# A change to a kernel

A Trainium2 kernel in raw Bass for eight cores. Each change is traced through the code before it is run; then its result is given, and at the end why.

## The kernel

This version passes the check below. Parts that the changes do not touch are left out, as marked.

~~~python
from contextlib import ExitStack, contextmanager
import concourse.bass as bass
from concourse import mybir
F32 = mybir.dt.float32
F32R = mybir.dt.float32r
BF16 = mybir.dt.bfloat16
ALU = mybir.AluOpType
ACT = mybir.ActivationFunctionType
AX = mybir.AxisListType
P = 128
D = 128
B, S = 2, 1024
CORES = 8
SHARE = CORES // B
OWN = S // SHARE
OC = OWN // P
H = 16
BANK = 512
CB = BANK // P
CH = S // P
NB = S // BANK
# ... lines 22 to 28 stand in the diff
FC = F // P
HS = 64
XP = S // H
NP = OWN // XP
EPS = 1e-5
BIG = 1e30
class Phase:
    def __init__(self, nc, tag):
        self.nc, self.tag, self.buffers, self.semaphores = nc, tag, ExitStack(), []
    def sb(self, name, shape, dt=F32):
        return self.buffers.enter_context(self.nc.sbuf_tensor(f"{self.tag}_{name}", shape, dt))
    def sem(self, name):
        self.semaphores.append(self.nc.alloc_semaphore(name=f"{self.tag}_{name}"))
        return self.semaphores[-1]
    @contextmanager
    def block(self):
# ... lines 45 to 49 left out
class Banks:
    def __init__(self, ph, tensors):
        self.full = [ph.sem(f"bank{i}_full") for i in range(len(tensors))]
        self.free = [ph.sem(f"bank{i}_free") for i in range(len(tensors))]
        self.tensors = tensors
    def place(self, n):
        return n % len(self.tensors), n // len(self.tensors)
    def claim(self, pe, place):
        b, i = place
        if i:
            pe.wait_ge(self.free[b], i)
        return self.tensors[b]
    def filled(self, eng, place):
        b, i = place
        eng.wait_ge(self.full[b], i + 1)
        return self.tensors[b]
    def read(self, eng, place):
        b, i = place
        eng.wait_ge(self.free[b], i + 1)
class Kept:
    def __init__(self, nc, stack):
        def sb(name, shape, dt=F32):
            return stack.enter_context(nc.sbuf_tensor(name, shape, dt))
# ... lines 73 to 80 left out
        self.identr = sb("identr", [P, P], F32R)
# ... lines 82 to 89 left out
    def keep_warm(self, pe, times, cols=BANK, bank=7):
        for _ in range(times):
            pe.matmul(self.bank(bank)[:, 0:cols], self.maskq[:, 0:P], self.maskq[:, 0:cols], start=True, stop=True)
    def fill(self, pe, times, w):
        for _ in range(times):
# ... lines 95 to 97 left out
class HeadBuffers:
    def __init__(self, nc, stack, later):
        def sb(name, shape, dt=F32):
            return stack.enter_context(nc.sbuf_tensor(name, shape, dt))
        self.X = later.w1[:, 0:CB, :].rearrange("p e (c d) -> p (e c) d", d=D)
        self.XT = later.w1[:, CB:, :].rearrange("p e f -> p (e f)")
        self.qp = sb("qp", [P, G, S], F32R)
        self.hw = [sb(f"hw{i}", [P, 4, P]) for i in range(2)]
        self.hb = [sb(f"hb{i}", [P, 2]) for i in range(2)]
        self.vb = [sb(f"vb{i}", [P, D]) for i in range(2)]
        self.bo = sb("bo", [P, D])
        self.ob = sb("ob", [P, 1])
        self.own = sb("own_sb", [P, SHARE])
# ... lines 111 to 120 stand in the diff
        self.rr = sb("rr", [P, BANK], F32R)
        self.sel = sb("sel_sb", [P, P], F32R)
        self.ctc = sb("ctc", [P, S])
class Load:
    def __init__(self, K, hb, t):
        self.K, self.hb, self.t = K, hb, t
    def place(self, ph):
        self.mf = ph.sb("mask", [P, P])
        self.s_id, self.s_w, self.s_m, self.s_pick, self.s_zero, self.s_clear, self.s_small = (ph.sem(x) for x in (
            "identity", "weights", "masks", "rounded_constants", "zeros", "mask_cleared", "constants"))
        self.s_x = [ph.sem(f"x{n}") for n in range(NB)]
        self.s_t, self.s_xt = ph.sem("transposed"), ph.sem("transposes_out")
    def sync(self, sp):
        K, hb, t = self.K, self.hb, self.t
        xv = t["x"].rearrange("(c p) d -> p c d", p=P)
        sp.dma_start(hb.X[:, 0:CB, :], xv[:, 0:CB, :]).then_inc(self.s_x[0], 16)
        sp.dma_start(K.ident[:], t["ident"]).then_inc(self.s_id, 16)
        sp.dma_start(hb.X[:, CB:, :], xv[:, CB:, :]).then_inc(self.s_x[1], 16)
        for dst, src in [(hb.hw[0][:], t["hw0"]), (hb.hb[0][:], t["hb0"]), (hb.vb[0][:], t["vb0"].partition_broadcast(P))]:
            sp.dma_start(dst, src).then_inc(self.s_w, 16)
        sp.dma_start(self.mf[:], t["mask"]).then_inc(self.s_m, 16)
        small = [(hb.onerow[:], t["onerow"]), (hb.rows[:], t["rows"]), (hb.sums[:], t["sums"]), (hb.pack[:], t["pack"])]
        for dst, src in small:
            sp.dma_start(dst, src).then_inc(self.s_small, 16)
        sp.wait_ge(self.s_small, 16 * len(small))
    def gpsimd(self, pool):
        pool.memset(self.hb.v[:], 0.0).then_inc(self.s_zero, 1)
        pool.wait_ge(self.s_zero, 1)
        pool.memset(self.hb.v[:].rearrange("p c g (j r) -> p (c g j) r", r=32)[:, :, ONE:ONE + 1], 1.0)
        t, rounded = self.t, [(self.hb.pick, "pick"), (self.K.identr, "ident"), (self.hb.sel, "sel")]
        for dst, name in rounded:
            pool.dma_start(dst[:], t[name]).then_inc(self.s_pick, 16)
        K, hb = self.K, self.hb
# ... lines 154 to 156 left out
        pool.wait_ge(self.s_clear, 1)
        pool.tensor_copy(K.maskq[:, BANK - P:], self.mf[:])
        pool.wait_ge(self.s_pick, 16 * len(rounded))
    def vector(self, dve):
        K, hb = self.K, self.hb
# ... lines 162 to 167 stand in the diff
    def tensor(self, pe):
        K, hb = self.K, self.hb
        pe.wait_ge(self.s_clear, 1)
        K.keep_warm(pe, 7, BANK - P)
        pe.wait_ge(self.s_id, 16)
        for n in range(NB):
# ... lines 174 to 178 left out
def project_phase(nc, K, hb, tag, layer, queries, load=None):
    ph = Phase(nc, tag)
    banks = Banks(ph, [K.bank(i) for i in range(6)])
    s_hi = ph.sem("hi_made")
    nq = queries.shape[1]
    width = min(BANK, nq)
    units = [(0, BANK * n, BANK) for n in range(NB)] + [(1, a, width) for a in range(0, nq, width)] + \
            [(2, BANK * n, BANK) for n in range(NB)]
    if load:
        load.place(ph)
        units.sort(key=lambda u: u[1])
    weights, bias, vb = hb.hw[layer], hb.hb[layer], hb.vb[layer]
    rounded = [sum(kind < 2 for kind, _, _ in units[:n + 1]) for n in range(len(units))]
    with ph.block() as block:
# ... lines 193 to 198 stand in the diff
                load.tensor(pe)
            for n, (kind, a, cols) in enumerate(units):
                w = banks.claim(pe, banks.place(n))
                if load:
                    pe.wait_ge(load.s_xt, a // BANK + 1)
                if kind < 2:
                    last = pe.matmul(w[:, 0:cols], weights[:, kind, :], (queries if kind else hb.XT)[:, a:a + cols],
                                     start=True, stop=True)
                else:
                    for c in range(CB):
                        last = pe.matmul(w[:, P * c:P * c + P], hb.XT[:, a + P * c:a + P * c + P],
                                         weights[:, kind, :], start=True, stop=True)
                last.then_inc(banks.full[n % 6], 1)
        @block.scalar
        def _(act):
            if load:
                act.wait_ge(load.s_clear, 1)
                act.activation(K.table[:, 0:1], K.maskq[:, 0:1], ACT.Identity)
                act.wait_ge(load.s_w, 48)
            for n, (kind, a, cols) in enumerate(units):
                if kind < 2:
                    w = banks.filled(act, banks.place(n))
                    act.activation(hb.hi[kind][:, a:a + cols], w[:, 0:cols], ACT.Identity,
                                   bias=bias[:, kind:kind + 1]).then_inc(s_hi, 1)
        @block.vector
        def _(dve):
            if load:
                load.vector(dve)
                dve.wait_ge(load.s_w, 48)
                dve.wait_ge(load.s_zero, 1)
            for n, (kind, a, cols) in enumerate(units):
                w = banks.filled(dve, banks.place(n))
                if kind < 2:
                    dve.wait_ge(s_hi, rounded[n])
                    last = dve.scalar_tensor_tensor(hb.lo[kind][:, a:a + cols], w[:, 0:cols], bias[:, kind:kind + 1],
                                                    hb.hi[kind][:, a:a + cols].bitcast(F32), ALU.add, ALU.subtract)
                else:
                    c = a // P
                    last = dve.tensor_tensor(
                        hb.v[:, c:c + CB].rearrange("p c g (j r) -> p c (g j) r", r=32)[:, :, :, 0:HD],
                        w.rearrange("p (c h r) -> p c h r", c=CB, r=HD),
                        vb[:].rearrange("p (h r) -> p h r", r=HD).unsqueeze(1).broadcast_to([P, CB, H, HD]), ALU.add)
                last.then_inc(banks.free[n % 6], 1)
class Job:
    def __init__(self, g, q0, qw, causal):
        self.g, self.q0, self.qw, self.causal = g, q0, qw, causal
        self.chunks = range((q0 + qw) // P if causal else CH)
        self.halves = range(2 if self.chunks[-1] >= CB else 1)
# ... lines 247 to 250 left out
    def first(self, c):
# ... lines 252 to 254 left out
    def at(self, c, i):
        w = self.width(c)
        return slice(i * w, i * w + w)
    def ends_diagonal(self, i):
        c, j, heads = self.tiles[i]
        return self.causal and P * c >= self.q0 and j + heads == HG
    def keys(self, c, x):
# ... lines 262 to 264 left out
def attention_steps(jobs, late):
    timed, made, last = [], set(), len(jobs) - 1
    lagging = []
    for n in range(last + 1):
        job, done = jobs[n], 0
        total = sum((HG + HG) * job.width(c) for c in job.chunks)
        for c in job.chunks:
# ... lines 272 to 276 left out
            if len(lagging) > LAG:
                timed.append((n + done / total, lagging.pop(0)))
                done += HG * job.width(c)
                if n and c == LAG - 1:
                    timed.append((n + done / total, ("out", n - 1, 0)))
    timed += [(last + 1.1, weigh) for weigh in lagging] + [(last + 1.5, ("out", last, 0))]
    for n, job in enumerate(jobs):
        count = len(job.maxima)
        timed += [(n - 1 + MAX_FROM + (MAX_TO - MAX_FROM) * (i + 0.5) / count, ("max", n, i)) for i in range(count)]
        timed.append((n - 1 + TOP_AT, ("top", n, 0)))
        for x in job.halves:
# ... lines 288 to 294 stand in the diff
            timed += [(n + at, (kind, n, 0)) for kind, at in (("sums", 1.6), ("spread", 1.7), ("pack", 1.8))]
# ... lines 296 to 309 stand in the diff
    inv = [ph.sb(f"inv{i}", [P, widest]) for i in range(2)]
    ct = [ph.sb(f"ct{i}", [P, widest]) for i in range(2)]
    dn = ph.sb("dn", [P, 2, 16])
    rd = ph.sb("rd", [P, 16])
    inverses = [ph.sb(f"inverses{i}", [P, CB * HG]) for i in range(2)]
    rh = ph.sb("rh", [P, 2, 16], F32R)
    banks = Banks(ph, [K.bank(i) for i in range(WORK)])
    tiles = [K.bank(WORK + i) for i in range(TILES)]
    o_ps = K.bank(WORK + TILES)
    s_step = ph.sem("vector_step")
    s_mx = ph.sem("half_maxima")
    s_st, s_p, s_pv, s_oe = (ph.sem(x) for x in ("scores", "exp_done", "weighed", "outputs_read"))
    s_dn, s_rd, s_rr, s_ct = (ph.sem(x) for x in (
        "denominators_spread", "reciprocals", "reciprocals_back", "context"))
# ... lines 324 to 353 stand in the diff
                    sp.dma_start(dn[:, n % 2, 0:qw // 32],
                                 oe[n % OUTPUTS][ONE::32, 0:qw].rearrange("j (a f) -> j a f", a=32)).then_inc(s_dn, 16)
                if kind == "reciprocal":
                    qw = jobs[n].qw
                    sp.wait_ge(s_rd, n + 1)
                    if n:
                        banks.read(sp, work["inverse", n - 1, 0])
                    for part in range(2):
                        sp.dma_start(rr[ONE + part::32, 0:qw].bitcast(F32).rearrange("j (a f) -> j a f", a=32),
                                     rh[:, part, 0:qw // 32].bitcast(F32)).then_inc(s_rr, 16)
                if kind == "out" and n == 0:
                    for dst, src in ahead:
                        sp.dma_start(dst, src).then_inc(s_ahead, 16)
                if kind == "inverse":
                    job = jobs[n]
                    sp.wait_ge(s_ct, n + 1)
                    for j in range(HG):
                        sp.dma_start(hb.ctc[HD * (HG * job.g + j):HD * (HG * job.g + j + 1), job.q0:job.q0 + job.qw],
                                     ct[n % 2][32 * j:32 * j + HD, 0:job.qw]).then_inc(s_ctc[n % 2], 16)
            for i in range(2):
                sp.wait_ge(s_ctc[i], 16 * HG * len(jobs[i:last - late + 1:2]))
            if ahead:
                sp.wait_ge(s_ahead, 16 * len(ahead))
# ... lines 377 to 387 stand in the diff
                    pool.wait_ge(s_p, chunk_tiles[n, c])
                    pool.affine_select(x, x, [[0, HG], [1, P]], ALU.is_ge, zero, base=0,
                                       channel_multiplier=-1).then_inc(s_sel, 1)
                if kind == "inverse":
                    job = jobs[n]
                    banks.read(pool, work[s])
                    if n >= 2:
                        pool.wait_ge(s_ctc[n % 2], 16 * HG * (n // 2))
                    pool.tensor_tensor(ct[n % 2][:, 0:job.qw], oe[n % OUTPUTS][:, 0:job.qw], inv[n % 2][:, 0:job.qw],
                                       ALU.mult).then_inc(s_ct, 1)
        @block.scalar
        def _(act):
# ... lines 400 to 423 stand in the diff
                    c, j, heads = job.tiles[i]
                    at, a, w = tile_no[n, i], job.first(c), job.width(c)
                    act.wait_ge(s_st, at + 1)
                    if chunk_no[n, c] >= RING:
                        act.wait_ge(s_pv, chunk_no[n, c] - RING + 1)
                    act.activation(pr[chunk_no[n, c] % RING][:, j:j + heads, a:a + w],
                                   tiles[at % TILES][:, 0:heads * w].rearrange("p (j q) -> p j q", q=w),
                                   ACT.Exp, scale=scale).then_inc(s_p, 1)
                if kind == "out":
                    act.wait_ge(s_pv, chunk_no[n, jobs[n].chunks[-1]] + 1)
                    if n >= OUTPUTS:
                        act.wait_ge(s_ct, n - OUTPUTS + 1)
                    act.activation(oe[n % OUTPUTS][:, 0:jobs[n].qw], o_ps[:, 0:jobs[n].qw], ACT.Copy).then_inc(s_oe, 1)
                if kind == "pack":
                    job, w = jobs[n], banks.filled(act, work[s])
                    r = slice(32 * job.g, 32 * job.g + 32)
                    act.activation(hb.ctc[r, job.q0:job.q0 + job.qw], w[r, 0:job.qw], ACT.Copy)\
                       .then_inc(banks.free[work[s][0]], 1)
                if kind == "inverse":
                    w = banks.filled(act, work[s])
                    if n >= 2:
                        act.wait_ge(s_ct, n - 1)
                    act.activation(inv[n % 2][:, 0:jobs[n].qw], w[:, 0:jobs[n].qw], ACT.Copy)\
                       .then_inc(banks.free[work[s][0]], 1)
        @block.vector
# ... lines 449 to 455 stand in the diff
                                          hb.onerow[:, j:j + 1], ALU.mult, ALU.add).then_inc(s_kd[at], 1)
                    dve.wait_ge(s_kd[at], HG)
                    dve.sem_inc(banks.free[work[s][0]], 1)
                if kind == "sums":
                    w, cols = banks.filled(dve, work[s]), HG * (jobs[n].qw // P)
                    dve.reciprocal(inverses[n % 2][:, 0:cols], w[:, 0:cols]).then_inc(banks.free[work[s][0]], 1)
                if kind == "spread":
                    w, qw = banks.filled(dve, work[s]), jobs[n].qw
                    if n - 2 > last - late:
                        banks.filled(dve, work["pack", n - 2, 0])
                    elif n >= 2:
                        dve.wait_ge(s_ctc[n % 2], 16 * HG * (n // 2))
                    dve.tensor_tensor(ct[n % 2][:, 0:qw], oe[n % OUTPUTS][:, 0:qw], w[:, 0:qw], ALU.mult)\
                       .then_inc(banks.free[work[s][0]], 1)
                if kind == "max":
                    job = jobs[n]
                    c, x, j, heads = job.maxima[i]
                    w, keys = banks.filled(dve, work[s]), job.keys(c, x)
                    mz = hb.mz[:, n % 2]
# ... lines 475 to 481 stand in the diff
                                w[:, keys * h:keys * h + keys], w[:, keys * h:keys * h + keys], K.maskq[:, BANK - keys:], -1.0, BIG,
                                ALU.add, ALU.min, dst[:, h:h + 1])
                    else:
                        last_read = dve.reduce_max(dst, w[:, 0:heads * keys].rearrange("p (j k) -> p j k", j=heads),
                                                   AX.X, negate=True)
                    last_read.then_inc(banks.free[work[s][0]], 1)
# ... lines 488 to 494 stand in the diff
                    dve.wait_ge(s_dn, 16 * (n + 1))
                    dve.reciprocal(rd[:, 0:f], dn[:, n % 2, 0:f]).then_inc(s_step, 1)
                    if n:
                        dve.wait_ge(s_rr, 32 * n)
# ... lines 499 to 501 left out
                    dve.tensor_tensor(rh[:, 1, 0:f], rd[:, 0:f], rh[:, 0, 0:f].bitcast(F32), ALU.subtract)\
                       .then_inc(s_rd, 1)
        @block.tensor
        def _(pe):
# ... lines 506 to 543 stand in the diff
                                         kpad[:, job.g, j + h, BANK * x:BANK * x + keys], start=True, stop=True)
                    last.then_inc(banks.full[work[s][0]], 1)
                if kind == "score":
                    job = jobs[n]
                    c, j, heads = job.tiles[i]
                    at, a, w = tile_no[n, i], job.first(c), job.width(c)
                    if i == 0:
                        banks.read(pe, work["top", n, 0])
                    if at >= TILES:
                        pe.wait_ge(s_p, at - TILES + 1)
# ... lines 554 to 557 left out
                if kind == "weigh":
                    job, c = jobs[n], i
                    a = job.first(c)
                    if (n, c) in selected:
                        pe.wait_ge(s_sel, selected[n, c] + 1)
# ... lines 563 to 571 left out
                if kind == "sums":
# ... lines 573 to 575 left out
                    for c in range(jobs[n].qw // P):
                        last_pass = pe.matmul(w[:, HG * c:HG * c + HG], oe[n % OUTPUTS][:, P * c:P * c + P], hb.sums[:],
                                              start=True, stop=True)
                    last_pass.then_inc(banks.full[work[s][0]], 1)
                if kind == "spread":
                    w = banks.claim(pe, work[s])
                    banks.read(pe, work["sums", n, 0])
                    for c in range(jobs[n].qw // P):
                        for j in range(HG):
                            each = inverses[n % 2][:, HG * c + j:HG * c + j + 1].broadcast_to([P, 32])
                            last_pass = pe.matmul(w[32 * j:32 * j + 32, P * c:P * c + P], each, K.ident[:],
                                                  start=True, stop=True)
                    last_pass.then_inc(banks.full[work[s][0]], 1)
                if kind == "pack":
                    w, g, qw = banks.claim(pe, work[s]), jobs[n].g, jobs[n].qw
                    banks.read(pe, work["spread", n, 0])
                    pe.matmul(w[32 * g:32 * g + 32, 0:qw], hb.pack[:], ct[n % 2][:, 0:qw], start=True,
                              stop=True).then_inc(banks.full[work[s][0]], 1)
                if kind == "inverse":
                    w = banks.claim(pe, work[s])
                    pe.wait_ge(s_rr, 32 * (n + 1))
                    pe.matmul(w[:, 0:jobs[n].qw], hb.sel[:], rr[:, 0:jobs[n].qw], start=True,
                              stop=True).then_inc(banks.full[work[s][0]], 1)
WARM = 14
def norm_phase(nc, K, tag, X, XT, add, hb=None, out=None, split=False, router=None):
    ph = Phase(nc, tag)
# ... lines 602 to 604 left out
    cols = P * cb
    bias = hb.bo[:] if add == "context" else K.pb[:]
# ... lines 607 to 613 left out
    banks = Banks(ph, [K.bank(0), K.bank(1)])
# ... lines 615 to 619 left out
    with ph.block() as block:
        @block.sync
        def _(sp):
            if out is not None:
                ov = out.rearrange("(c p) d -> p c d", p=P)
                for n in range(nb):
                    sp.wait_ge(s_x, n + 1)
                    sp.dma_start(ov[:, cb * n:cb * n + cb, :], X[:, cb * n:cb * n + cb, :]).then_inc(K.s_out, 16)
                sp.wait_ge(K.s_out, 16 * nb)
        @block.gpsimd
        def _(pool):
            for n in range(nb):
                xs = X[:, cb * n:cb * n + cb, :]
                other = xs if add == "moe" else K.acc[:] if add == "clip" else bias.unsqueeze(1).broadcast_to([P, cb, D])
                pool.tensor_tensor(z[:, n], xs, other, ALU.add).then_inc(s_z, 1)
        @block.scalar
        def _(act):
# ... lines 637 to 649 left out
            for n in range(nb):
# ... lines 651 to 653 left out
                for c in range(cb):
                    last = act.activation(X[:, cb * n + c, :], z[:, n, c, :], ACT.Identity,
                                          bias=shift[:, n % 2, c:c + 1], scale=rs[:, n % 2, c:c + 1])
# ... lines 657 to 664 left out
        def _(dve):
            steps = [0]
# ... lines 667 to 713 left out
        def _(pe):
# ... lines 715 to 743 left out
def route_phase(nc, K, hb, tag, rw):
    ph = Phase(nc, tag)
# ... lines 746 to 748 left out
    with ph.block() as block:
        @block.tensor
        def _(pe):
            pe.matmul(w, hb.hw[1][:, 3, :], hb.ctc[:, 0:OWN], start=True, stop=True).then_inc(s_y, 1)
            K.keep_warm(pe, 8)
            pe.wait_ge(s_mt, 1)
            for c in range(OC):
                pe.matmul(K.bank(6)[:, P * c:P * c + rw.shape[1]], mt[:, P * c:P * c + P], rw[:], start=True, stop=True)
        @block.scalar
        def _(act):
            act.wait_ge(s_y, 1)
            act.activation(mt[:], w, ACT.Identity, bias=hb.ob[:]).then_inc(s_mt, 1)
            act.activation(K.xh[:], w, ACT.Identity, bias=hb.ob[:]).then_inc(s_xh, 1)
        @block.vector
        def _(dve):
            dve.wait_ge(s_mt, 1)
            dve.wait_ge(s_xh, 1)
            dve.tensor_tensor(K.xl[:], mt[:], K.xh[:].bitcast(F32), ALU.subtract)
class Experts:
    def __init__(self, nc, stack, tag, experts):
        def sb(name, shape, dt=F32):
            return stack.enter_context(nc.sbuf_tensor(f"{tag}_{name}", shape, dt))
# ... lines 771 to 783 left out
def experts_phase(nc, K, ex, tag, weights, floor, plus, ahead=(), later=(), split=False):
    ph = Phase(nc, tag)
# ... lines 786 to 791 left out
    one = ph.sb("one", [P, 2, OC, E])
# ... lines 793 to 801 left out
    s_ahead = ph.sem("ahead")
# ... lines 803 to 805 left out
    with ph.block() as block:
        @block.sync
        def _(sp):
            for dst, src in ahead:
                sp.dma_start(dst, src).then_inc(s_ahead, 16)
            for dst, src in later:
                sp.dma_start(dst, src).then_inc(K.s_ex1, 16)
            if ahead:
                sp.wait_ge(s_ahead, 16 * len(ahead))
        @block.gpsimd
        def _(pool):
            pool.memset(comb[:], 0.0).then_inc(s_comb, 1)
            for e in range(0 if split else E):
                pool.wait_ge(s_wh, e + 1)
                pool.tensor_tensor(ex.w1l[:, e, :], ex.w1[:, e, :], ex.w1h[:, e, :].bitcast(F32),
                                   ALU.subtract).then_inc(s_ws, 1)
        @block.scalar
        def _(act):
            for e in range(0 if split else E):
                act.activation(ex.w1h[:, e, :], ex.w1[:, e, :], ACT.Copy).then_inc(s_wh, 1)
            K.load_table(act, ACT.Exp)
            act.wait_ge(s_e, 1)
            act.activation(pb[:], lg[:], ACT.Exp).then_inc(s_s, 1)
            K.load_table(act, ACT.Gelu, 1)
            for e in range(E):
                w = up_banks.filled(act, up_banks.place(e))
                if e >= 2:
                    act.wait_ge(s_dn, e - 1)
                for f in range(FC):
                    last = act.activation(hid[e % 2][:, f, :], w[:, OWN * f:OWN * f + OWN], ACT.Gelu,
                                          bias=ex.b1[:, e, f:f + 1])
                    if f < FC - 1:
                        last.then_inc(s_g, 1)
                last.then_inc(up_banks.free[e % 3], 1)
                if e == 1:
                    act.wait_ge(s_ct, 1)
                    act.activation(combt[:], K.bank(7)[:, 0:OWN].rearrange("p (c t) -> p c t", c=OC),
                                   ACT.Copy).then_inc(s_ctr, 1)
        @block.vector
        def _(dve):
            steps = [0]
# ... lines 847 to 920 left out
class RowWeights:
    def __init__(self, nc, stack):
        def sb(name, shape):
            return stack.enter_context(nc.sbuf_tensor(name, shape, F32))
# ... lines 925 to 935 left out
def row_steps():
    timed, lagging = [], []
# ... lines 938 to 961 left out
def rows_phase(nc, K, rw, tag, scale, spare, ex, loaded):
    ph = Phase(nc, tag)
# ... lines 964 to 970 left out
    mx = ph.sb("mx", [P, 2, CB, 2])
    mz = ph.sb("mz", [P, 2, CH, P], F32R)
    ri = ph.sb("ri", [P, BANK])
    on = [ph.sb(f"on{n}", [P, BANK]) for n in range(NP)]
    vd = [nc.dram_tensor(f"{tag}_values{i}", [P * H, HS], F32).ap() for i in range(OC)]
    banks = Banks(ph, [K.bank(i) for i in range(ROW_WORK)])
# ... lines 977 to 979 left out
    s_rnd, s_qd, s_kb = ph.sem("rounded"), ph.sem("queries_hi_twice"), ph.sem("keys_hi_twice")
    s_vd, s_v, s_mx = ph.sem("values_in_dram"), ph.sem("values_in_rows"), ph.sem("half_maxima")
    s_sel, s_wh = ph.sem("masked"), ph.sem("w1_rounded")
    s_st, s_p, s_pv, s_add, s_on = (ph.sem(x) for x in ("scores", "exp_done", "weighed", "added", "normalized"))
    steps = row_steps()
    work = {s: banks.place(n) for n, s in enumerate(s for s in steps if s[0] in ROW_WORK_STEPS)}
    TILES, UNITS = len(ROW_TILES), len(ROW_MAXIMA)
    chunk_tiles = {c: i + 1 for i, (c, _) in enumerate(ROW_TILES)}
    def heads(x, rows, h, odd):
        return x[rows, :].rearrange("p (t i) -> p i t", i=H)[:, 8 * h + odd:8 * h + 8:2, :]
    with ph.block() as block:
        @block.sync
        def _(sp):
            for kind, n, i in steps:
                if kind == "project" and i == 1:
                    sp.wait_ge(s_rnd, 8 * n + 4)
                    sp.dma_start(qa[n][HS:P, :].bitcast(F32), qa[n][0:HS, :].bitcast(F32)).then_inc(s_qd, 16)
                if kind == "project" and i == 3:
                    sp.wait_ge(s_rnd, 8 * n + 8)
                    sp.dma_start(kb[n][0:HS, :].bitcast(F32), ka[n][0:HS, :].bitcast(F32)).then_inc(s_kb, 16)
                if kind == "project" and i == 5:
                    for h in range(2):
                        banks.read(sp, work["project", n, 4 + h])
                    sp.dma_start(vd[n].rearrange("(x i) k -> x (i k)", i=H), vs[:]).then_inc(s_vd, 16)
                    sp.wait_ge(s_vd, 16 * (n + 1))
                    sp.dma_start(v[n], vd[n].rearrange("(c p) k -> p c k", p=P)).then_inc(s_v, 16)
        @block.gpsimd
        def _(pool):
            pool.memset(mz[:].bitcast(F32), 0.0).then_inc(s_const, 1)
            pool.memset(ones[:], 1.0).then_inc(s_const, 1)
            pool.wait_ge(s_const, 2)
            for i in range(OC):
                pool.memset(kb[i][HS:HS + 1, :].bitcast(F32), 1.0).then_inc(s_one, 1)
            pool.wait_ge(s_one, OC)
            zero, e = pool.to_reg(0.0), 0
            for n in range(NP):
                for c in range(CH):
                    x = (pr[c] if c else ps[n % 2])[:, 0:P]
                    pool.wait_ge(s_p, TILES * n + chunk_tiles[c])
                    pool.affine_select(x, x, [[1, P]], ALU.is_ge, zero, base=0, channel_multiplier=-1).then_inc(s_sel, 1)
                    if n and c < CH - 2 and e < ex.n:
                        if e == 0:
                            pool.wait_ge(K.s_ex1, loaded)
                        pool.tensor_copy(ex.w1h[:, e, :], ex.w1[:, e, :]).then_inc(s_wh, 1)
                        pool.wait_ge(s_wh, e + 1)
                        pool.tensor_tensor(ex.w1l[:, e, :], ex.w1[:, e, :], ex.w1h[:, e, :].bitcast(F32), ALU.subtract)
                        e += 1
        @block.scalar
        def _(act):
            K.load_table(act, ACT.Exp)
            for s in steps:
# ... lines 1031 to 1048 left out
                if kind == "score":
                    c, x = ROW_TILES[i]
                    a, b = row_tile(c, x)
                    at = TILES * n + i
# ... lines 1053 to 1058 left out
                    dst = pr[c][:, a - P * c:b - P * c] if c else ps[n % 2][:, a:b]
                    act.activation(dst, tiles[at % ROW_SCORES][:, 0:b - a], ACT.Exp, scale=scale).then_inc(s_p, 1)
        @block.vector
        def _(dve):
            dve.wait_ge(s_const, 2)
            for s in steps:
                kind, n, i = s
                if kind == "project" and ROW_PROJECTIONS[i][0] != "v":
                    what, h = ROW_PROJECTIONS[i]
                    w = banks.filled(dve, work[s])
                    hi, lo, rows = (ka, ka, slice(HS, P)) if what == "k" else (qa, qb, slice(0, HS))
# ... lines 1070 to 1075 left out
                if kind == "max":
# ... lines 1077 to 1080 left out
                    w, cols = banks.filled(dve, work[s]), min(BANK, P * (c + 1) - BANK * x)
                    dst = mx[:, n % 2, c - CB, x:x + 1] if c >= CB else mz[:, n % 2, c, HS:HS + 1]
# ... lines 1083 to 1114 left out
        def _(pe):
            for s in steps:
# ... lines 1117 to 1130 left out
                if kind == "max":
                    c, x = ROW_MAXIMA[i]
                    w, cols = banks.claim(pe, work[s]), min(BANK, P * (c + 1) - BANK * x)
# ... lines 1134 to 1156 left out
                if kind == "score":
                    c, x = ROW_TILES[i]
                    a, b = row_tile(c, x)
                    at, pair, s0 = TILES * n + i, n // 2, S * (n % 2)
# ... lines 1161 to 1164 left out
                    if at >= ROW_SCORES:
                        pe.wait_ge(s_p, at - ROW_SCORES + 1)
# ... lines 1167 to 1171 left out
                if kind == "weigh":
                    pe.wait_ge(s_sel, CH * n + i + 1)
# ... lines 1174 to 1183 left out
                if kind == "denominators":
# ... lines 1185 to 1192 left out
                    last.then_inc(banks.full[work[s][0]], 1)
                if kind == "out":
# ... lines 1195 to 1202 left out
                    last.then_inc(banks.full[work[s][0]], 1)
def build(nc, t):
    with ExitStack() as stack:
        K = Kept(nc, stack)
        ex0 = Experts(nc, stack, "ex0", E0)
        layer0 = ExitStack()
        hb = HeadBuffers(nc, layer0, ex0)
        project_phase(nc, K, hb, "project0", 0, hb.XT, Load(K, hb, t))
        small = [(hb.hw[1][:], t["hw1"]), (hb.hb[1][:], t["hb1"]), (hb.vb[1][:], t["vb1"].partition_broadcast(P)),
                 (hb.bo[:], t["bo0"].partition_broadcast(P)), (hb.ob[:], t["ob1"]), (hb.own[:], t["own"]),
                 (K.pb[:], t["pb2"].partition_broadcast(P))]
# ... lines 1214 to 1220 stand in the diff
                        ex0.loads(t, 0))
        route_phase(nc, K, hb, "route0", K.router[0][0])
        layer0.close()
        with ExitStack() as layer1:
# ... lines 1225 to 1228 left out
            with ExitStack() as moe0:
                ex0.split_buffers(nc, moe0)
                experts_phase(nc, K, ex0, "moe0", K.router[0], 0.0, 1e-8, later=second,
                              ahead=[(rw.wq[:], t["wq2"]), (rw.wk[:], t["wk2"]),
# ... lines 1233 to 1239 left out
def kernel(**inputs):
# ... lines 1241 to 1245 left out
    def head_columns(w, stride, hd):
        out = np.zeros(w.shape[:-1] + (H, HD), f32)
        out[..., :hd] = w.reshape(w.shape[:-1] + (H, stride))[..., :hd]
        return out.reshape(w.shape[:-1] + (H * HD,))
    def head_weights(wk, bk, wq, bq, wv, bv, wo, hd):
        return (np.stack([head_columns(wk, hd, hd), head_columns(wq, HD, hd), head_columns(wv, hd, hd),
                          head_columns(wo.T, hd, hd).T], axis=1),
                np.stack([head_columns(bk, hd, hd), head_columns(bq, HD, hd)], axis=1), head_columns(bv, hd, hd))
# ... lines 1254 to 1268 stand in the diff
                                 a["L0_ffn_v_b"], a["L0_ffn_o_w"][:lat], HD // 2)
    wq, wk, wv = (a[f"L1_attn_W{x}"].transpose(1, 0, 2) for x in "qkv")
# ... lines 1271 to 1278 stand in the diff
        "pack": ((rows[:, None] // 32 == np.arange(32) // HD) & (rows[:, None] % 32 == np.arange(32) % HD)).astype(f32),
        "hw0": hw0, "hb0": hb0, "vb0": vb0, "bo0": a["L0_attn_bo"],
        "hw1": hw1, "hb1": hb1, "vb1": vb1, "ob1": a["L0_ffn_o_b"].reshape(D, 1),
        "rw0": a["L0_ffn_router_w"],
        "rb0": a["L0_ffn_router_b"],
        "rank0": np.tile(np.arange(E0, 0, -1, dtype=f32), (P, 1)),
# ... lines 1285 to 1291 left out
        "rank1": np.tile(np.arange(E1, 0, -1, dtype=f32), (P, 1)),
# ... lines 1293 to 1313 left out
~~~

## The check

Each version is built for the chip and then run in the instruction-level simulator with its race detector on. The run must end, and the outputs must be finite and agree with the reference within bounds. A version can fail by a data race, a semaphore race, a deadlock, NaN or inf, wrong values, a read of memory that it has not written, or a refusal by the build. The simulator fills memory that was never written with NaN and refuses most reads of bytes that still belong to an earlier tile.

## Change 1, to the kernel above

~~~diff
--- before.py
+++ after.py
@@ -22,7 +22,7 @@
 G = 4
 HG = H // G
 HD = D // H
-MROW = 0
+MROW = 96
 ONE = HD
 E0, E1 = 8, 14
 F = 256
@@ -111,10 +111,11 @@
         self.sums = sb("sums_sb", [P, HG])
         self.pack = sb("pack_sb", [P, 32])
         self.rows = sb("rows_sb", [P, HG])
-        self.onerow = sb("onerow_sb", [P, HG + 1])
+        self.onerow = sb("onerow_sb", [P, HG])
         self.hi = [sb(f"{x}hi", [P, S], F32R) for x in "kq"]
         self.lo = [sb(f"{x}lo", [P, S], F32R) for x in "kq"]
-        self.pick = sb("pick", [P, 4, G, P], F32R)
+        self.pick = sb("pick", [P, 4, P], F32R)
+        self.kc = [sb(f"kc{i}", [P, S], F32R) for i in range(2)]
         self.kpad = sb("kpad", [P, G, HG, S], F32R)
         self.v = sb("v", [P, CH, G, P])
         self.mz = sb("mz", [P, 2, CB, P], F32R)
@@ -162,6 +163,9 @@
         dve.memset(K.maskq[:], 0.0).then_inc(self.s_clear, 1)
         dve.memset(hb.mz[:].bitcast(F32), 0.0)
         dve.memset(hb.rr[:].bitcast(F32), 0.0)
+        for i in range(2):
+            dve.memset(hb.kc[i][MROW:, :].bitcast(F32), 0.0)
+        dve.memset(hb.qp[MROW:, :, :].bitcast(F32), 0.0)
         for n in range(NB):
             dve.wait_ge(self.s_t, n + 1)
             dve.tensor_copy(hb.XT[:, BANK * n:BANK * n + BANK], K.bank(6 + n)).then_inc(self.s_xt, 1)
@@ -193,6 +197,10 @@
         if load:
             block.sync(load.sync)
             block.gpsimd(load.gpsimd)
+        else:
+            @block.gpsimd
+            def _(pool):
+                pool.memset(hb.qp[MROW:, :, 0:nq].bitcast(F32), 0.0)
         @block.tensor
         def _(pe):
             if load:
@@ -288,7 +296,8 @@
             if (job.g, x) not in made:
                 made.add((job.g, x))
                 timed.append((n - 2 + KEYS_AT + 0.1 * x, ("keys", job.g, x)))
-        timed.append((n - 2 + KEYS_AT + 0.25, ("queries", n, 0)))
+        if not job.g:
+            timed.append((n - 2 + KEYS_AT + 0.25, ("queries", 0, job.q0 // BANK)))
         if n <= last - late:
             timed += [(n + 2 + RECIPROCAL_AT, ("reciprocal", n, 0)), (n + INVERSE_AT, ("inverse", n, 0))]
         else:
@@ -296,14 +305,14 @@
     return [s for _, s in sorted(timed, key=lambda x: x[0])]
 MAX_FROM, MAX_TO, TOP_AT, KEYS_AT, RECIPROCAL_AT, INVERSE_AT = -0.3, 0.7, 0.8, 0.0, 0.1, 2.6
 LAG = 2
-WORK_STEPS = ("max", "top", "keys", "queries", "inverse", "sums", "spread", "pack")
+WORK_STEPS = ("max", "top", "inverse", "sums", "spread", "pack")
 WORK, TILES = 4, 3
 RING, OUTPUTS = 3, 4
-def attention_phase(nc, K, hb, tag, jobs, scale, late, ahead=(), clear=False):
+def attention_phase(nc, K, hb, tag, jobs, scale, late, ahead=(), first=False):
     ph = Phase(nc, tag)
     kpad, qp, v, rr = hb.kpad, hb.qp, hb.v, hb.rr
     widest = max(job.qw for job in jobs)
-    kc = [ph.sb(f"kc{i}", [P, BANK], F32R) for i in range(2)]
+    kc = hb.kc
     pr = [ph.sb(f"pr{i}", [P, HG, widest]) for i in range(RING)]
     mx = ph.sb("mx", [P, 2, CB, 2, HG])
     oe = [ph.sb(f"oe{i}", [P, widest]) for i in range(OUTPUTS)]
@@ -324,30 +333,35 @@
     s_ctc = [ph.sem(f"context_packed{i}") for i in range(2)]
     s_ahead = ph.sem("ahead")
     steps, last = attention_steps(jobs, late), len(jobs) - 1
-    work = {s: banks.place(n) for n, s in enumerate(s for s in steps if s[0] in WORK_STEPS)}
+    nq = max(job.q0 + job.qw for job in jobs)
+    picked = [s for s in steps if s[0] in ("keys", "queries") and not s[1]]
+    work = {s: banks.place(n) for n, s in enumerate(s for s in steps if s[0] in WORK_STEPS or s in picked)}
     tile_no = {s[1:]: n for n, s in enumerate(s for s in steps if s[0] == "score")}
     chunk_no = {s[1:]: n for n, s in enumerate(s for s in steps if s[0] == "weigh")}
     keys_no = {s[1:]: n for n, s in enumerate(s for s in steps if s[0] == "keys")}
     s_kd = [ph.sem(f"keys_padded{i}") for i in range(len(keys_no))]
-    DIRECT = len(jobs[0].halves)
+    s_kc, s_qd = ([ph.sem(f"{x}_strips{g}") for g in range(1, G)] for x in ("key", "query"))
     selected = {(s[1], jobs[s[1]].tiles[s[2]][0]): at for at, s in enumerate(
         s for s in steps if s[0] == "score" and jobs[s[1]].ends_diagonal(s[2]))}
-    s_sel, s_clear = ph.sem("masked"), ph.sem("planes_cleared")
+    s_sel = ph.sem("masked")
     chunk_tiles = {}
     for (n, i), at in tile_no.items():
         chunk_tiles[n, jobs[n].tiles[i][0]] = at + 1
     with ph.block() as block:
         @block.sync
         def _(sp):
+            for g in range(1, G):
+                heads = slice(32 * g, 32 * g + 32)
+                if g > 2:
+                    for x in range(NB):
+                        sp.wait_ge(s_kd[keys_no[g - 2, x]], HG)
+                for strip, part in enumerate((hb.hi, hb.lo, hb.hi)):
+                    sp.dma_start(kc[g % 2][32 * strip:32 * strip + 32, :].bitcast(F32),
+                                 part[0][heads, :].bitcast(F32)).then_inc(s_kc[g - 1], 16)
+                for strip, part in enumerate((hb.hi, hb.hi, hb.lo)):
+                    sp.dma_start(qp[32 * strip:32 * strip + 32, g, 0:nq].bitcast(F32),
+                                 part[1][heads, 0:nq].bitcast(F32)).then_inc(s_qd[g - 1], 16)
             for kind, n, i in steps:
-                if kind == "keys" and keys_no[n, i] >= DIRECT:
-                    at, a = keys_no[n, i], slice(BANK * i, BANK * i + BANK)
-                    banks.read(sp, work[kind, n, i])
-                    if clear:
-                        sp.wait_ge(s_clear, at - DIRECT + 1)
-                    for j in range(HG):
-                        r = slice(32 * j, 32 * j + 32)
-                        sp.dma_start(kpad[r, n, j, a].bitcast(F32), kc[at % 2][r, :].bitcast(F32)).then_inc(s_kd[at], 16)
                 if kind == "out" and n <= last - late:
                     qw = jobs[n].qw
                     sp.wait_ge(s_oe, n + 1)
@@ -377,11 +391,14 @@
         @block.gpsimd
         def _(pool):
             zero = pool.to_reg(0.0)
-            if clear:
-                for g, x in [k for k in keys_no if keys_no[k] >= DIRECT]:
-                    pool.memset(kpad[:, g, :, BANK * x:BANK * x + BANK].bitcast(F32), 0.0).then_inc(s_clear, 1)
             for s in steps:
                 kind, n, i = s
+                if kind == "keys" and n:
+                    a = slice(BANK * i, BANK * i + BANK)
+                    pool.wait_ge(s_kc[n - 1], 16 * 3)
+                    for j in range(HG):
+                        pool.tensor_scalar(kpad[:, n, j, a], kc[n % 2][:, a].bitcast(F32), hb.rows[:, j:j + 1],
+                                           hb.onerow[:, j:j + 1], ALU.mult, ALU.add).then_inc(s_kd[keys_no[n, i]], 1)
                 if kind == "score" and jobs[n].ends_diagonal(i):
                     c = jobs[n].tiles[i][0]
                     x = pr[chunk_no[n, c] % RING][:, :, jobs[n].first(c):jobs[n].first(c) + P]
@@ -400,24 +417,19 @@
             K.load_table(act, ACT.Exp)
             for s in steps:
                 kind, n, i = s
-                if kind == "keys":
-                    at = keys_no[n, i]
-                    if at == 0:
-                        w = banks.filled(act, work[s])
-                        for j in range(HG):
-                            act.activation(kpad[:, n, j, BANK * i:BANK * i + BANK], w, ACT.Identity,
-                                           bias=hb.onerow[:, j:j + 1], scale=hb.rows[:, j:j + 1]).then_inc(s_kd[at], 1)
-                        act.wait_ge(s_kd[at], HG)
-                        act.sem_inc(banks.free[work[s][0]], 1)
-                    elif at >= DIRECT:
-                        w = banks.filled(act, work[s])
-                        if at >= DIRECT + 2:
-                            act.wait_ge(s_kd[at - 2], 16 * HG)
-                        act.activation(kc[at % 2][:], w, ACT.Identity,
-                                       bias=hb.onerow[:, HG:]).then_inc(banks.free[work[s][0]], 1)
-                if kind in ("queries", "top"):
+                if kind == "keys" and not n and not i:
+                    w, at = banks.filled(act, work[s]), keys_no[n, i]
+                    for j in range(HG):
+                        act.activation(kpad[:, n, j, 0:BANK], w, ACT.Identity,
+                                       bias=hb.onerow[:, j:j + 1], scale=hb.rows[:, j:j + 1]).then_inc(s_kd[at], 1)
+                    act.wait_ge(s_kd[at], HG)
+                    act.sem_inc(banks.free[work[s][0]], 1)
+                if kind == "queries":
+                    act.activation(qp[0:MROW, 0, BANK * i:min(nq, BANK * i + BANK)], banks.filled(act, work[s])[0:MROW, 0:min(nq, BANK)],
+                                   ACT.Copy).then_inc(banks.free[work[s][0]], 1)
+                if kind == "top":
                     job, w = jobs[n], banks.filled(act, work[s])
-                    act.activation(qp[:, job.g, job.q0:job.q0 + job.qw], w[:, 0:job.qw], ACT.Copy)\
+                    act.activation(qp[MROW:, job.g, job.q0:job.q0 + job.qw], w[MROW:, 0:job.qw], ACT.Copy)\
                        .then_inc(banks.free[work[s][0]], 1)
                 if kind == "score":
                     job = jobs[n]
@@ -449,7 +461,7 @@
         def _(dve):
             for s in steps:
                 kind, n, i = s
-                if kind == "keys" and 0 < keys_no[n, i] < DIRECT:
+                if kind == "keys" and not n and i:
                     w, at = banks.filled(dve, work[s]), keys_no[n, i]
                     for j in range(HG):
                         dve.tensor_scalar(kpad[:, n, j, BANK * i:BANK * i + BANK], w, hb.rows[:, j:j + 1],
@@ -475,7 +487,7 @@
                     if n >= 2 and i == 0:
                         banks.filled(dve, work["top", n - 2, 0])
                     dst = mx[:, n % 2, c, x, j:j + heads] if len(job.halves) == 2 else \
-                        mz[:, c, 32 * j + MROW:32 * (j + heads):32]
+                        mz[:, c, MROW + j:MROW + j + heads]
                     if job.diagonal(c, x):
                         for h in range(heads):
                             last_read = dve.tensor_tensor_reduce(
@@ -488,7 +500,7 @@
                     if len(job.halves) == 2 and i == len(job.maxima) - 1:
                         for unit in range(max(0, i - WORK + 1), i + 1):
                             banks.read(dve, work["max", n, unit])
-                        dve.tensor_tensor(mz[:, 0:job.qw // P, MROW::32], mx[:, n % 2, 0:job.qw // P, 0, :],
+                        dve.tensor_tensor(mz[:, 0:job.qw // P, MROW:MROW + HG], mx[:, n % 2, 0:job.qw // P, 0, :],
                                           mx[:, n % 2, 0:job.qw // P, 1, :], ALU.min).then_inc(s_mx, 1)
                 if kind == "reciprocal":
                     f = jobs[n].qw // 32
@@ -506,38 +518,42 @@
             pairs = 0
             for s in steps:
                 kind, n, i = s
-                if kind == "keys":
-                    w = banks.claim(pe, work[s])
-                    pe.matmul(w, hb.pick[:, 0, n], hb.hi[0][:, BANK * i:BANK * i + BANK], start=True, stop=False)
-                    pe.matmul(w, hb.pick[:, 1, n], hb.lo[0][:, BANK * i:BANK * i + BANK], start=False,
-                              stop=True).then_inc(banks.full[work[s][0]], 1)
-                if kind in ("queries", "top"):
+                if kind == "keys" and not n:
+                    w, a = banks.claim(pe, work[s]), slice(BANK * i, BANK * i + BANK)
+                    pe.matmul(w, hb.pick[:, 0], hb.hi[0][:, a], start=True, stop=False)
+                    pe.matmul(w, hb.pick[:, 1], hb.lo[0][:, a], start=False, stop=True)\
+                      .then_inc(banks.full[work[s][0]], 1)
+                if kind == "queries":
+                    w, a = banks.claim(pe, work[s]), slice(BANK * i, min(nq, BANK * i + BANK))
+                    cols = a.stop - a.start
+                    pe.matmul(w[:, 0:cols], hb.pick[:, 2], hb.hi[1][:, a], start=True, stop=False)
+                    pe.matmul(w[:, 0:cols], hb.pick[:, 3], hb.lo[1][:, a], start=False, stop=True)\
+                      .then_inc(banks.full[work[s][0]], 1)
+                if kind == "top":
                     job, w = jobs[n], banks.claim(pe, work[s])
-                    a = slice(job.q0, job.q0 + job.qw)
-                    if kind == "top" and len(job.halves) == 2:
+                    if len(job.halves) == 2:
                         pairs += 1
                         pe.wait_ge(s_mx, pairs)
-                    elif kind == "top":
+                    else:
                         for unit in range(max(0, len(job.maxima) - WORK), len(job.maxima)):
                             banks.read(pe, work["max", n, unit])
-                    pe.matmul(w[:, 0:job.qw], hb.pick[:, 2, job.g], hb.hi[1][:, a], start=True, stop=False)
-                    last_pass = pe.matmul(w[:, 0:job.qw], hb.pick[:, 3, job.g], hb.lo[1][:, a], start=False,
-                                          stop=kind == "queries")
-                    if kind == "top":
-                        for c in range(job.qw // P):
-                            last_pass = pe.matmul(w[:, P * c:P * c + P], hb.mz[:, n % 2, c, :], K.identr[:], start=False,
-                                                  stop=c == job.qw // P - 1)
+                    for c in range(job.qw // P):
+                        last_pass = pe.matmul(w[:, P * c:P * c + P], hb.mz[:, n % 2, c, :], K.identr[:], start=True,
+                                              stop=True)
                     last_pass.then_inc(banks.full[work[s][0]], 1)
                 if kind == "max":
                     job = jobs[n]
                     c, x, j, heads = job.maxima[i]
                     w, keys = banks.claim(pe, work[s]), job.keys(c, x)
                     if n + i == 0:
-                        K.keep_warm(pe, 14 if clear else 5)
+                        K.keep_warm(pe, 14 if first else 5)
                     if i == 0:
-                        banks.read(pe, work["queries", n, 0])
+                        if job.g:
+                            pe.wait_ge(s_qd[job.g - 1], 16 * 3)
+                        else:
+                            banks.read(pe, work["queries", 0, job.q0 // BANK])
                         for y in job.halves:
-                            pe.wait_ge(s_kd[keys_no[job.g, y]], HG if keys_no[job.g, y] < DIRECT else 16 * HG)
+                            pe.wait_ge(s_kd[keys_no[job.g, y]], HG)
                     for h in range(heads):
                         q = job.q0 + P * c
                         last = pe.matmul(w[:, keys * h:keys * h + keys], qp[:, job.g, q:q + P],
@@ -1214,7 +1230,7 @@
         for i, (w, b, rank) in enumerate(K.router):
             small += [(w[:], t[f"rw{i}"]), (b[:], t[f"rb{i}"].partition_broadcast(P)), (rank[:], t[f"rank{i}"])]
         attention_phase(nc, K, hb, "attn0", [Job(g, q0, qw, True) for q0, qw, g in CAUSAL_ORDER], HD ** -0.5, 3, small,
-                        clear=True)
+                        first=True)
         norm_phase(nc, K, "norm0", hb.X, hb.XT, "context", hb=hb)
         project_phase(nc, K, hb, "project1", 1, K.xto[:])
         attention_phase(nc, K, hb, "attn1", [Job(g, 0, OWN, False) for g in range(G)], (HD // 2) ** -0.5, 2,
@@ -1254,15 +1270,10 @@
     zero = np.zeros(D, f32)
     rows = np.arange(P)
     later = rows[:, None] < rows[None, :]
-    pick = np.zeros((P, 4, G, P), f32)
-    for g in range(G):
-        for j in range(HG):
-            for r in range(HD):
-                src, dst = HD * (HG * g + j) + r, 32 * j + r
-                pick[src, 0, g, [dst + HD, dst + 3 * HD]] = 1.0
-                pick[src, 1, g, dst + 2 * HD] = 1.0
-                pick[src, 2, g, [dst + HD, dst + 2 * HD]] = 1.0
-                pick[src, 3, g, dst + 3 * HD] = 1.0
+    pick = np.zeros((P, 4, P), f32)
+    for which, strips in enumerate(((0, 2), (1,), (0, 1), (2,))):
+        for strip in strips:
+            pick[np.arange(32), which, 32 * strip + np.arange(32)] = 1.0
     hw0, hb0, vb0 = head_weights(a["L0_attn_Wk"], zero, a["L0_attn_Wq"], zero, a["L0_attn_Wv"], zero, a["L0_attn_Wo"], HD)
     lat = D // 2
     hw1, hb1, vb1 = head_weights(a["L0_ffn_k_w"], a["L0_ffn_k_b"], a["L0_ffn_q_w"], a["L0_ffn_q_b"], a["L0_ffn_v_w"],
@@ -1271,8 +1282,8 @@
     arrays = {
         "ident": np.eye(P, dtype=f32),
         "mask": np.where(later, f32(-BIG), f32(0.0)),
-        "rows": (rows[:, None] // 32 == np.arange(HG)).astype(f32),
-        "onerow": np.stack([rows == 32 * j + MROW for j in range(HG)] + [rows % 32 == MROW], axis=1).astype(f32),
+        "rows": ((rows[:, None] < MROW) & (rows[:, None] % 32 // HD == np.arange(HG))).astype(f32),
+        "onerow": (rows[:, None] == MROW + np.arange(HG)).astype(f32),
         "pick": pick,
         "sel": ((rows[:, None] // 32 == rows[None, :] // 32) & (rows[:, None] % 32 // 2 == ONE // 2)).astype(f32),
         "sums": ((rows[:, None] // 32 == np.arange(HG)) & (rows[:, None] % 32 == ONE)).astype(f32),
~~~

### Trace

1. The hunks in order.
 - `MROW` goes from 0 to 96.
 - `onerow` becomes [P, HG], `pick` becomes [P, 4, P], and `kc` moves into HeadBuffers as two [P, S] tensors.
 - `Load.vector` clears rows 96 to 127 of `kc` and `qp`.
 - `project_phase` without a load gains a Pool clear of `qp[MROW:]`.
 - `attention_steps` emits "queries" only for group 0.
 - `WORK_STEPS` loses "keys" and "queries"; `picked` returns their group-0 forms.
 - `s_kc` and `s_qd` arrive; `s_clear` and `DIRECT` go.
 - SP copies strips for groups 1 to 3; Pool expands `kc` into `kpad`.
 - ScalarE, VectorE and TensorE handle group 0 and "top" separately.
 - The host arrays `pick`, `rows` and `onerow` follow.

2. Space per partition. `pick` shrinks from 4·4·128·4 = 8192 to 2048 bytes. `kc` in HeadBuffers adds 2·1024·4 = 8192, and the attention phase drops 2·512·4 = 4096. Attention therefore falls by about 2 KiB, and other layer-0 phases rise by about 2 KiB. Growth is small and the total cannot be formed.

3. Arithmetic layout. Do the three strips give the same product? Keys take hi, lo, hi and queries take hi, hi, lo at rows 0, 32 and 64. The sum is khi·qhi + klo·qhi + khi·qlo. `pick` strips (0,2), (1,), (0,1), (2,) give the same for group 0, whose source rows are 0 to 31. For head j, `rows` keeps rows with `rows % 32 // HD == j` below 96, and `onerow` sets row 96+j to 1. The reduced maximum for head j goes into `mz` column 96+j, and the transpose puts it on row 96+j of the bank. The layouts agree.

4. Rows 96 to 127 of `qp` during "max". They must be zero, because `kpad` holds a 1 at row 96+j. In layer 0, `dve.memset(hb.qp[MROW:, :, :]...)` clears all four groups. In layer 1, `pool.memset(hb.qp[MROW:, :, 0:nq]...)` clears 256 columns during project1, the same range attn1 uses. "top" then writes only `qp[MROW:, job.g, job.q0:...]`. Columns of another causal job stay zero until its own top.

5. Can "top" overwrite rows still read by its max matmuls? TensorE issues top after the maxima, and ScalarE waits for its full bank. The Trainium skill's TensorE page says matmuls start and end in program order, so the maxima are done. Scores wait with `banks.read(pe, work["top", n, 0])`. Ordered on both sides.

6. `kc` rows 96 to 127 feed `kc*rows + onerow` on Pool. VectorE clears them in Load, and later DMAs touch rows 0 to 95 only. So 0·0 + 1 lands on row 96+j and no unwritten byte enters. `kpad` planes are written on all 128 partitions, for group 0 from a full PSUM bank. The removed `planes_cleared` memsets are thus not needed.

7. The DMA counts. Each group sends three copies into `s_kc[g-1]` and three into `s_qd[g-1]`. The waits are for 16·3 = 48, the whole sum, so partial increments of different copies cannot satisfy them early. The semaphores are separate per group. The sources `hb.hi` and `hb.lo` are finished in the preceding project phase; the block exit lines are left out. Query copies read 0:nq only, which is the written range in layer 1.

8. `kc` reuse. Group 1 uses slot 1, group 2 slot 0, group 3 slot 1. Before group 3, SP waits `s_kd[keys_no[1, x]]` to HG = 4 for x = 0 and 1, and each Pool `tensor_scalar` increments once per head. The waits cover all eight reads of slot 1, so the overwrite is ordered.

9. Can that SP wait hang? In attn1 with jobs g = 0 to 3, keys of group 1 sort at -1.0 and -0.9, of group 2 at 0, of group 3 at 1.0. Pool reaches group 1 after only the group-1 DMAs, releases SP, and SP sends group 3 before Pool needs it. In attn0 the order is `CAUSAL_ORDER`, whose definition is left out. An order with every first half before every second half would put keys (3,0) before (1,1) on Pool and lock it with SP. An order with second halves first, or group by group, passes. This point cannot be decided from the printed lines.

10. "queries" once per group-0 job is keyed by `job.q0 // BANK`. Two group-0 jobs in one 512-column bank would repeat a key and disturb `work`. With jobs of 512 columns the keys are distinct: 0 and 1. In attn1 nq = 256 and there is one key. The width is in the same left-out definition; `mz` and `mx` with CB chunks allow 512.

11. "top" in one bank. Each chunk's transpose uses `start=True`, which the Trainium skill's PSUM page says clears bits in the bank, not data. No chunk accumulates onto another, so the earlier columns stand. ScalarE reads `w[MROW:, ...]`, all written.

12. Bank bookkeeping. `picked` keeps exactly the group-0 keys and queries, and TensorE claims under `not n` for keys; "queries" is emitted only with n = 0. Keys (0,0) is released by ScalarE through `sem_inc` after its four writes, and keys (0,1) by VectorE. Each claimed bank gets one full and one free increment.

13. Operands. Pool reads and writes SBUF only (`kc`, `kpad`, `rows`, `onerow`), so the ban on PSUM is respected. Partition starts are 0, 32, 64 and 96. Scalars are [P, 1] fp32. The max path waits `s_qd` at 48 for g > 0 and `s_kd` at HG for every half, so both matmul operands are complete.

14. The riskiest new access is the reload of `kc[1]` for group 3, closed by the wait on both group-1 `s_kd` counts. The residual danger is the hidden causal order, which could turn that wait into a hang. Nothing printed shows a fault, so the forecast is that the version passes.

Verdict before the run: it passes the check (chance of passing: 76 in 100).

### Result

The version passed the check. It also gave the right result on a Trainium2 chip.

## Why change 1 passed

A near version failed with a data race:

~~~text
RaceCondition: Serialization hazard (Pool instruction with Q7 core 0 writing SBUF partitions 96-111 then Pool instruction with Q7 core 6 writing SBUF partitions 96-111): the earlier instruction is Pool instruction #5 and engine Pool is only synchronized with Pool instructions through #4 when the current instruction issues; two Q7 cores both reading, or both writing, the same 16 SBUF partitions at the same time can corrupt data and hang the Pool engine (seen on trn2 hardware). Make the Pool engine wait for the earlier instruction's completion before it issues the current one.
Earlier instruction:
I-66 :  PL Memset out=[dt.float32@qp_set+393216:[[4096, 32], [1, 4096]]] mode=Const constant=0 
[cut]
~~~

From that version to this one:

~~~diff
--- before.py
+++ after.py
@@ -146,5 +146,4 @@
         sp.wait_ge(self.s_small, 16 * len(small))
     def gpsimd(self, pool):
-        pool.memset(self.hb.qp[MROW:, :, :].bitcast(F32), 0.0)
         pool.memset(self.hb.v[:], 0.0).then_inc(self.s_zero, 1)
         pool.wait_ge(self.s_zero, 1)
@@ -167,4 +166,5 @@
         for i in range(2):
             dve.memset(hb.kc[i][MROW:, :].bitcast(F32), 0.0)
+        dve.memset(hb.qp[MROW:, :, :].bitcast(F32), 0.0)
         for n in range(NB):
             dve.wait_ge(self.s_t, n + 1)
@@ -344,5 +344,5 @@
     selected = {(s[1], jobs[s[1]].tiles[s[2]][0]): at for at, s in enumerate(
         s for s in steps if s[0] == "score" and jobs[s[1]].ends_diagonal(s[2]))}
-    s_sel, s_clear = ph.sem("masked"), ph.sem("planes_cleared")
+    s_sel = ph.sem("masked")
     chunk_tiles = {}
     for (n, i), at in tile_no.items():
~~~

The place most easily broken is the clear of rows 96 to 127 of `qp`, which the "max" matmuls need as zeros because `kpad` holds a 1 at row `96 + j`. In this version VectorE does it: `dve.memset(hb.qp[MROW:, :, :].bitcast(F32), 0.0)` in `Load.vector`. Pool's queue in `Load.gpsimd` then starts directly with the full-partition memset of `hb.v`, which is followed by `pool.wait_ge(self.s_zero, 1)` before the next Pool write.

The near version placed the same clear on Pool, ahead of the `hb.v` memset, with no increment and no wait. The message's earlier instruction is that `Memset` on `qp_set` with 32 partitions. Counted from the operand's start, core 0 serves partitions 96 to 111 there, while in an operand starting at partition 0 core 6 does. The later instruction is cut off; it is likely the `hb.v` memset. Two cores could write the same 16 partitions at once.

The deciding rule comes from the message; the Trainium skill's GPSIMD page supports the part that consecutive Pool instructions are no barrier between cores. In `project1` the Pool clear of `qp[MROW:, :, 0:nq]` remains, but it is the only printed Pool instruction of that block. The attention-phase Pool work is full-partition, so its cores keep one map. The removed `s_clear` semaphore does not bear on the race.

The trace in hindsight. The forecast was right. The trace never tested the Pool core map, which is the risk the near version exposes: step 4 named both `qp` clears and their engines but only asked about zeros, and step 13 checked Pool for PSUM alone.

Strip sums, the 48 of three copies, the eight `kc` slot-1 reads and the byte counts recount correctly.

Steps 9 and 10 rested on the left-out `CAUSAL_ORDER`; the run settles that this order neither locks SP with Pool nor repeats a query key fatally. Step 7 relied on left-out block-exit lines. Step 14 named the `kc[1]` reload as riskiest; it is closed by the `s_kd` waits.

To carry over. When a clear of a partition range that does not start at 0 is put on Pool, check that a wait or an explicit drain stands between it and any neighbouring Pool instruction that also writes those partitions from another start, since the cores are counted from each operand's own start; moving it to VectorE removes that pair.
